# A change to a kernel

A Trainium2 kernel in raw Bass for eight cores. Each change is traced through the code before it is run; then its result is given, and at the end why.

## The inputs

From the reference program:

~~~python
kernel_name = 'mk_early_fusion_embed_d2_tok_img1024_r4_cbd2b0'
~~~

The reference program's inputs, by name, type and shape, before any split over the cores:

~~~text
x: float32 [4, 3, 224, 224]
x_txt: int32 [4, 512]
mask_BS_i1_0: int32 [4, 512]
L0_tok_weight: float32 [256, 768]
L0_tok_class_token: float32 [1, 1, 256]
L0_tok_pos_embedding: float32 [1, 1, 256]
L0_txt_emb: float32 [28, 256]
L0_txt_pca_lookup: float32 [28, 20]
L0_txt_proj_w: float32 [20, 256]
L0_txt_proj_b: float32 [256]
L0_txt_fus_w: float32 [512, 256]
L0_txt_fus_b: float32 [256]
L0_txt_ln_g: float32 [256]
L0_txt_ln_b: float32 [256]
L0_attn_Wqkv: float32 [256, 768]
L0_attn_Wproj: float32 [256, 256]
L0_attn_lambda_q1: float32 [128]
L0_attn_lambda_k1: float32 [128]
L0_attn_lambda_q2: float32 [128]
L0_attn_lambda_k2: float32 [128]
L0_ffn_w_gate: float32 [1024, 256]
L0_ffn_w_up: float32 [1024, 256]
L0_ffn_w_down: float32 [256, 1024]
L1_attn_Wq: float32 [16, 256, 64]
L1_attn_bq: float32 [16, 64]
L1_attn_Wk: float32 [16, 256, 64]
L1_attn_bk: float32 [16, 64]
L1_attn_Wv: float32 [16, 256, 64]
L1_attn_bv: float32 [16, 64]
L1_attn_Wc: float32 [1024, 256]
L1_attn_bc: float32 [256]
L1_ffn_norm1_w: float32 [256]
L1_ffn_w1: float32 [1024, 256]
L1_ffn_act_scale: float32 [1]
L1_ffn_act_bias: float32 [1]
L1_ffn_norm2_w: float32 [1024]
L1_ffn_w2: float32 [256, 1024]
~~~

## The kernel

This version passes the check below. Parts that the changes do not touch are left out, as marked.

~~~python
from contextlib import ExitStack
import concourse.bass as bass
from concourse import mybir
F32 = mybir.dt.float32
BF16 = mybir.dt.bfloat16
F32R = mybir.dt.float32r
I32 = mybir.dt.int32
ALU = mybir.AluOpType
ACT = mybir.ActivationFunctionType
AX = mybir.AxisListType
P = 128
NCORES = 8
# ... lines 13 to 21 left out
NT = -(-T // P)
TP = NT * P
TAIL = T - (NT - 1) * P
TILES = NT
D = 256
DC = D // P
# ... lines 28 to 32 left out
OWN = P // 2
OWN_TAIL = (TAIL + 1) // 2
OWN_T = (NT - 1) * OWN + OWN_TAIL
OTHER_T = T - OWN_T
OWN_TILES = -(-OWN_T // P)
class Kernel:
    def __init__(self, nc, args, out, ctx):
# ... lines 40 to 49 left out
        self.hown = self.sb(ctx, "h_own", [P, OWN_TILES, D], F32)
# ... lines 51 to 79 left out
    def place_parts(self):
        ctx, self.stage = self.ctx, "all_"
        self.wq_parts, self.wk_parts = [[self.sb(ctx, f"{w}_{n}", [P, 2, DC, 2, DK], F32) for n in PARTS] for w in ("wq", "wk")]
        self.perm, self.sel = self.sb(ctx, "perm", [P, 2, P], F32), self.sb(ctx, "sel", [P, OWN], F32)
        self.later = self.sb(ctx, "later", [P, 2, P], BF16)
        self.n1, self.n2, self.sab = self.sb(ctx, "n1", [P, D], F32), self.sb(ctx, "n2", [P, FF], F32), self.sb(ctx, "sab", [P, 2], F32)
    def weight_parts(self, eng, m, s_upper, before, s_rest):
        both = ((self.wq, self.wq_parts), (self.wk, self.wk_parts))
        for w, parts in both:
            upper_part(eng, parts[0][:, m % 2, :, :, :], w[:, :, 2 * m:2 * m + 2, :]).then_inc(s_upper, 1)
        eng.wait_ge(s_upper, before + 2)
        for w, parts in both:
            rest_part(eng, parts[1][:, m % 2, :, :, :], w[:, :, 2 * m:2 * m + 2, :], parts[0][:, m % 2, :, :, :]).then_inc(s_rest, 1)
# ... lines 93 to 125 left out
WEIGHTS = ["L0_tok_weight", "L0_ffn_w_gate", "L0_ffn_w_up", "L0_ffn_w_down", "L1_ffn_w1", "L1_ffn_w2"]
# ... lines 127 to 166 left out
        q, kk, both = slice(0, 4), slice(4, 5), slice(0, 5)
# ... lines 168 to 185 left out
class Front:
    def __init__(self, k, heads, ctx):
        k.stage = "front_"
        rows = [k.a[n].shape[0] // P for n in WEIGHTS]
        cols = [k.a[n].shape[1] for n in WEIGHTS]
        self.rows, self.cols = rows, cols
        self.x = k.sb(ctx, "x", [P, HALF * PATCH], F32)
        self.w = [k.sb(ctx, f"w{i}", [P, rows[i], cols[i]], F32) for i in range(6)]
        self.tern = [k.sb(ctx, f"tern{i}", [P, rows[i], cols[i] + (P // 2 - PX_BLOCK if i == TOK else 0)], BF16) for i in range(6)]
# ... lines 195 to 205 left out
def stage_embed(k, front):
# ... lines 207 to 210 left out
    with ExitStack() as ctx:
# ... lines 212 to 262 left out
        s_len, s_rlen, s_fp, s_fu, s_own = sem("window_lengths"), sem("lengths_inverted"), sem("fused_pe"), sem("fused_ready"), sem("own_part")
# ... lines 264 to 268 left out
        with nc.Block() as block:
# ... lines 270 to 288 left out
            def _(pool):
# ... lines 290 to 312 left out
                pool.tensor_scalar(one_pass(oh[:, LEAD:LEAD + TXT]), ids[:, :], io_f[:, 0:1], None, ALU.is_equal).then_inc(s_tx, 1)
# ... lines 314 to 318 left out
                pool.tensor_tensor(one_pass(win[:, LEAD:LEAD + TXT]), mk[:, :], moh[:, 2:TXT + 2], ALU.add).then_inc(s_win, 1)
# ... lines 320 to 328 left out
            def _(act):
# ... lines 330 to 347 left out
                act.activation(embT[:, :, :], ps_tab[:, 0:DC * VOC].rearrange("p (c v) -> p c v", c=DC), ACT.Copy).then_inc(s_tbl, 1)
                act.activation(projT[:, :, :], ps_tab[:, 64:64 + DC * 20].rearrange("p (c v) -> p c v", c=DC), ACT.Copy).then_inc(s_tbl, 1)
                act.activation(pcaT[:, :], ps_tab[0:20, 128:128 + VOC], ACT.Copy).then_inc(s_tbl, 1)
# ... lines 351 to 354 left out
                act.activation(pp[:, :], ps_o[0:20, 0, 0:D], ACT.Copy).then_inc(s_tbl, 1)
# ... lines 356 to 358 left out
                act.activation(one_pass(tab1[0][:, :]), ps_o[0:VOC, 1, 0:D], ACT.Copy).then_inc(s_tbl, 1)
                act.wait_ge(s_trt, 4)
                act.activation(one_pass(tab2[0][:, :]), ps_tab[0:VOC, 0:D], ACT.Copy).then_inc(s_tbl, 1)
                def tok_out(g):
                    act.wait_ge(s_tr, g + 1)
                    act.activation(tokT[:, 4 * g:4 * g + 4, :], ps_t[:, g % 2, :].rearrange("p (a c) -> p a c", c=D), ACT.Copy).then_inc(s_ev, 1)
                for g in range(2):
                    tok_out(g)
                for t in range(NX):
                    act.wait_ge(s_fp, t + 1)
                    act.activation(fused[:, t, :], ps_o[:, t % 2, 0:D], ACT.Copy).then_inc(s_own, 1)
# ... lines 370 to 376 left out
            def _(dve):
# ... lines 378 to 418 left out
                for n, (tab, made) in enumerate(((tab1, ps_o[0:VOC, 1, 0:D]), (tab2, ps_tab[0:VOC, 0:D]))):
                    dve.wait_ge(s_tbl, 5 + n)
                    rest_part(dve, tab[1][:, :], made, tab[0][:, :]).then_inc(s_tbr, 1)
# ... lines 422 to 429 left out
                for t in range(NX):
                    dve.wait_ge(s_own, t + 1)
# ... lines 432 to 468 left out
            def _(pe):
# ... lines 470 to 518 left out
                def text(t):
                    if t >= 2:
                        pe.wait_ge(s_fu, t - 1)
                    for words, tab, cols in ((oh, tab1, slice(0, D)), (win, tab2, slice(D, 2 * D))):
                        for n, part in enumerate(tab):
                            last = pe.matmul(ps_o[:, t % 2, cols], one_pass(words[:, P * t:P * (t + 1)]), one_pass(part[:, :]), start=(n == 0), stop=(n == 1))
# ... lines 525 to 550 left out
def weight_unit(dve, k, front, which, ps_sum, s_tot, s_unit):
    lo, hi = which[0], which[-1] + 1
    dve.wait_ge(s_tot, 1)
    for i in which:
        dve.tensor_scalar(k.unit[:, i:i + 1], ps_sum[:, i:i + 1], 1.0 / (front.rows[i] * P * front.cols[i]), QEPS,
# ... lines 556 to 596 left out
PIECES = sorted(((j, q, n, B_AT[u] + c) for u, t in enumerate(B_TILES) for j, q, n, c in t), key=lambda x: (x[1] >= 512, x[0]))
# ... lines 598 to 607 left out
def stage_qkv(k, front):
# ... lines 609 to 611 left out
    with ExitStack() as ctx:
# ... lines 613 to 616 left out
        xn, xT, o = sb("xn", [P, TILES, D]), sb("xT", [P, 2, D]), sb("o", [P, TILES, 768])
# ... lines 618 to 623 left out
        s_xn, s_tr, s_xT, s_mm, s_oq, s_okv = sem("normed"), sem("turned"), sem("xT_ready"), sem("projected"), sem("q_out"), sem("kv_out")
# ... lines 625 to 637 left out
        with nc.Block() as block:
# ... lines 639 to 680 left out
            def _(act):
                norm_root(act, k, TILES, mv, sd, s_st, s_sd)
                def x_out(t):
# ... lines 684 to 686 left out
                    act.activation(xT[:, t % 2, :], ps_x[:, t % 2, 0:D], ACT.Copy).then_inc(s_xT, 1)
# ... lines 688 to 691 left out
                def weights_out(n):
                    act.wait_ge(s_wt, n + 1)
                    act.activation(jobs[n][2], ps_w[:, n % 2, :], ACT.Copy).then_inc(s_wev[0], 1)
# ... lines 695 to 697 left out
                for t in range(TILES):
# ... lines 699 to 701 left out
                    act.activation(o[:, t, 0:512], ps_q[:, t % 2, :], ACT.Copy).then_inc(s_oq, 1)
# ... lines 703 to 707 left out
            def _(pe):
                pe.matmul(ps_sum[:, FFN_WEIGHTS[0]:6], k.onesf[:, :], front.asum[:, FFN_WEIGHTS[0]:6], start=True, stop=True).then_inc(s_tot, 1)
                pe.wait_ge(front.s_wqkv, 16)
                def turn(t):
                    pe.wait_ge(s_xn, t + 1)
                    if t >= 2:
                        pe.wait_ge(s_xT, t - 1)
# ... lines 715 to 717 left out
                def project(t):
                    pe.wait_ge(s_xT, t + 1)
# ... lines 720 to 724 left out
                    for c in range(DC):
                        pe.matmul(ps_q[:, t % 2, :], xT[:, t % 2, c * P:(c + 1) * P], wqkv[:, c, 0:512], start=(c == 0), stop=(c == DC - 1))
                    for c in range(DC):
                        last = pe.matmul(ps_kv[:, t % 2, 0:256], xT[:, t % 2, c * P:(c + 1) * P], wqkv[:, c, 512:768], start=(c == 0), stop=(c == DC - 1))
# ... lines 729 to 744 left out
def stage_heads(k, front):
    nc, a = k.nc, k.a
    k.stage = "heads_"
    with ExitStack() as ctx:
# ... lines 749 to 779 left out
        with nc.Block() as block:
# ... lines 781 to 788 left out
            def _(pool):
# ... lines 790 to 801 left out
                def period(g):
                    s = g % 2
                    if 1 <= g <= NG:
                        pool.wait_ge(s_exp, 20 * g)
                        for piece in DIAGONAL:
                            _, _, cols, at = PIECES[piece]
                            block = e[:, 1 - s, :, at:at + min(P, cols)]
                            pool.affine_select(out=block, in_=block, compare_op=ALU.is_ge, fill=0.0, base=0,
                                               pattern=[[0, QH], [1, min(P, cols)]], channel_multiplier=-1).then_inc(s_sel, 1)
# ... lines 811 to 823 left out
            def _(act):
                def q_out(n, r):
                    act.wait_ge(s_Q, n + 1)
                    act.activation(qT[0:96, r, :], psQ[0:96, 0:TP], ACT.Copy).then_inc(s_qT, 1)
                def m_out(n, r):
                    act.wait_ge(s_M, n + 1)
                    act.activation(qT[96:98, r, 0:T + 1], psMb[96:98, 0:T + 1], ACT.Copy).then_inc(s_mT, 1)
# ... lines 831 to 854 left out
            def _(dve):
# ... lines 856 to 875 left out
                def maxima(n, s, between):
                    if n == 0:
                        dve.wait_ge(front.s_mask, 2)
                    for u, tile in enumerate(A_TILES):
                        dve.wait_ge(s_A, AU * n + u + 1)
                        for i, k0, cols, at in tile:
                            rows, bank = Q_ROWS[i], (AU * n + u) % 3
                            scores, far = psA[0:rows, bank, at:at + cols], mpart[0:rows, s, i % 2:i % 2 + 1]
                            if k0 + cols < Q_END[i]:
                                last = dve.tensor_reduce(far, scores, AX.X, ALU.max, negate=True)
                            else:
# ... lines 887 to 889 left out
                                last = dve.tensor_tensor_reduce(masked[0:rows, M_AT[i]:M_AT[i] + cols], scores, mask[0:rows, end - cols:end], -1.0, far if k0 else 3e38,
# ... lines 891 to 950 left out
            def _(pe):
# ... lines 952 to 971 left out
                def a_tile(n, r, s, u):
# ... lines 973 to 977 left out
                    for i, k0, cols, at in A_TILES[u]:
                        rows = Q_ROWS[i]
                        last = pe.matmul(psA[0:rows, bank, at:at + cols], qT[0:96, r, Q_AT[i]:Q_AT[i] + rows], kT[0:96, s, k0:k0 + cols],
                                         start=True, stop=True)
                    last.then_inc(s_A, 1)
                def scores_b(n, r, s, u):
# ... lines 984 to 987 left out
                    for j, q0, cols, at in B_TILES[u]:
                        last = pe.matmul(psB[:, (r + u) % 2, at:at + cols], kT[:, s, j * P:(j + 1) * P], qT[:, r, q0:q0 + cols],
                                         start=True, stop=True)
                    last.then_inc(s_B, 1)
                def pv(g, s, piece):
                    j, q0, cols, at = PIECES[piece]
# ... lines 994 to 998 left out
                    if q0 == j * P:
                        pe.wait_ge(s_sel, NT * g + DIAGONAL.index(piece) + 1)
                    bank, c0 = q0 // 512, q0 % 512
                    final = piece == len(PIECES) - 1 or PIECES[piece + 1][1] // 512 != bank
                    for r in range(QH):
                        last = pe.matmul(psO[32 * r:32 * r + 32, bank, c0:c0 + cols], v[:, s, j, :], e[:, s, r, at:at + cols],
# ... lines 1005 to 1060 left out
def stage_proj(k):
    nc, a = k.nc, k.a
    k.stage = "proj_"
    with ExitStack() as ctx:
# ... lines 1065 to 1073 left out
        s_T, s_aT, s_Y, s_yT = sem("turned"), [sem(f"aT_ready{c}") for c in range(DC)], sem("projected"), [sem(f"yT_ready{c}") for c in range(DC)]
# ... lines 1075 to 1080 left out
        with nc.Block() as block:
# ... lines 1082 to 1101 left out
            def _(dve):
                def slot_masks():
# ... lines 1104 to 1106 left out
                    dve.tensor_scalar(k.perm[:, :, :], k.slot_row[:, :, :], row_f[:, 0:1], None, ALU.is_equal).then_inc(s_perm, 1)
                    for n in range(2):
                        dve.tensor_scalar(k.later[:, n, :], k.slot_row[:, n, :], k.slot_col[:, n:n + 1], NEG, ALU.is_lt, ALU.mult).then_inc(s_later, 1)
                    dve.memset(k.sel[:, :], 0.0).then_inc(s_later, 1)
                    dve.wait_ge(s_later, 3)
                    dve.wait_ge(s_perm, 1)
                    dve.tensor_copy(k.sel[:, 0:OWN_TAIL], k.perm[:, 1, 0:OWN_TAIL]).then_inc(s_perm, 1)
# ... lines 1114 to 1128 left out
            def _(act):
                act.wait_ge(s_T, 1)
                act.activation(aT[:, 0, :].rearrange("p (two n) -> p two n", two=2), psT[:, 0:2, 0:TP // 2], ACT.Copy).then_inc(s_aT[0], 1)
                for c in range(DC):
                    act.wait_ge(s_Y, 2 * c + 2)
                    act.activation(yT[:, c, 512:T], psY[:, 2 * c + 1, 0:T - 512], ACT.Copy).then_inc(s_yT[c], 1)
                for t in range(TILES):
                    act.wait_ge(s_zt, t + 1)
                    act.activation(zT[:, t, :], psT[:, t % 4, 0:D], ACT.Copy).then_inc(s_zT, 1)
# ... lines 1138 to 1140 left out
            def _(pe):
# ... lines 1142 to 1146 left out
                for m in range(DC):
                    for i, (q0, q1) in enumerate(Y_PIECES):
                        for c in range(DC):
                            pe.wait_ge(s_aT[c], 1)
                            last = pe.matmul(psY[:, 2 * m + i, 0:q1 - q0], wp[:, c, m * P:(m + 1) * P], aT[:, c, q0:q1],
# ... lines 1152 to 1174 left out
def stage_ffn(k, second):
    nc, a = k.nc, k.a
    k.stage = "ffn1_" if second else "ffn0_"
    h, TL = (k.hown, OWN_TILES) if second else (k.h, TILES)
    with ExitStack() as ctx:
# ... lines 1180 to 1187 left out
        xT = sb("xT", [P, 2, D], BF16)
# ... lines 1189 to 1209 left out
        s_xh, s_ss, s_xr, s_xq = sem("normed"), sem("squares"), sem("rounded"), sem("xq_ready")
        s_magic = sem("magic")
        s_xt, s_xT, s_G, s_sg, s_hm = sem("x_turned"), sem("xT_ready"), sem("products"), sem("gate_ready"), sem("hidden_ready")
# ... lines 1213 to 1217 left out
        with nc.Block() as block:
# ... lines 1219 to 1226 left out
            def _(dve):
# ... lines 1228 to 1272 left out
                def rounded(t):
                    if t == 0 or not second and t < TL:
                        dve.tensor_scalar(xh[:, t, :], xh[:, t, :], inv[:, t:t + 1], MAGIC, ALU.mult, ALU.add).then_inc(s_xr if t else s_x0, 1)
# ... lines 1276 to 1278 left out
                def hidden(t, s):
                    for half in range(2):
                        cols = slice(512 * half, 512 * half + 512)
                        if second:
# ... lines 1283 to 1285 left out
                            dve.scalar_tensor_tensor(out=v0[:, s, cols], in0=sg[:, half, :], scalar=sab[:, 0:1], in1=sg[:, half, :],
                                                     op0=ALU.mult, op1=ALU.mult).then_inc(s_v0, 1)
                            dve.wait_ge(s_v0, 2 * t + half + 1)
                            dve.scalar_tensor_tensor(out=hm[:, s, cols], in0=v0[:, s, cols], scalar=sab[:, 1:2], in1=n2[:, cols],
                                                     op0=ALU.add, op1=ALU.mult).then_inc(s_hm, 1)
                        else:
                            dve.wait_ge(s_sg, 2 * t + half + 1)
                            dve.wait_ge(s_G, 2 * t + half + 1)
                            dve.tensor_tensor(hm[:, s, cols], sg[:, half, :], psU[:, half, :], ALU.mult).then_inc(s_hm, 1)
# ... lines 1295 to 1319 left out
                def last_hidden():
# ... lines 1321 to 1323 left out
                    for half in range(2):
                        cols = slice(512 * half, 512 * half + 512)
                        dve.wait_ge(s_hr, n + half + 1)
                        dve.tensor_scalar(hq[:, n % 2, cols], hr[:, n % 2, cols], -MAGIC, None, ALU.add).then_inc(s_hq, 1)
# ... lines 1328 to 1357 left out
            def _(act):
                magic = uc[:, 1:2]
                def round_up(b):
                    act.wait_ge(s_magic, 1)
                    act.wait_ge(s_sm, 1 + 9 * (b + 1))
                    for t in range(1, TL):
                        act.activation(xh[:, t, :], xh[:, t, :], ACT.Identity, bias=magic, scale=inv[:, t:t + 1]).then_inc(s_xr, 1)
                func = ACT.Relu if second else ACT.Silu
                def x_out(t, s):
# ... lines 1367 to 1369 left out
                    act.activation(xT[:, s, :], psX[:, 0:D], ACT.Copy).then_inc(s_xT, 1)
# ... lines 1371 to 1382 left out
                def rounding(t, s):
# ... lines 1384 to 1386 left out
                    for cols in HALVES if t == LAST else (slice(0, FF),):
                        act.activation(hr[:, s, cols], hm[:, s, cols], ACT.Identity, bias=magic[:, 0:1], scale=col[:, s, 6:7]).then_inc(s_hr, 1)
                def h_out(t, s):
                    if t < LAST:
                        act.wait_ge(s_ht, t + 1)
                        act.activation(hT[:, s, :], psH[:, :], ACT.Copy).then_inc(s_hT, 1)
                        return
                    for half, ps_ in enumerate((psH, psX)):
                        act.wait_ge(s_ht, t + half + 1)
                        act.activation(hT[:, s, HALVES[half]], ps_[:, 0:512], ACT.Copy).then_inc(s_hT, 1)
# ... lines 1397 to 1435 left out
            def _(pool):
# ... lines 1437 to 1439 left out
                def token_out(t):
                    if t < TL:
                        pool.wait_ge(s_xr, t)
# ... lines 1443 to 1455 left out
            def _(pe):
                def turn_x(t, s):
                    pe.wait_ge(s_xq, t + 1)
                    pe.wait_ge(s_xT, t)
# ... lines 1460 to 1462 left out
                def up(t, s):
                    pe.wait_ge(s_xT, t + 1)
                    for half in range(2):
# ... lines 1466 to 1469 left out
                        for w_, ps_ in ((firstT, psG), (upT, psU)):
                            if w_ is None:
                                continue
                            for c in range(DC):
                                last = pe.matmul(ps_[:, (2 * t + half) % G_BANKS, :], xT[:, s, c * P:(c + 1) * P], w_[:, c, 512 * half:512 * half + 512],
# ... lines 1475 to 1515 left out
PARTS = ("upper", "rest")
def one_pass(x):
    return x.bitcast(F32R)
def upper_part(eng, out, x):
    return eng.tensor_copy(one_pass(out), x)
def rest_part(eng, out, x, upper):
    return eng.tensor_tensor(one_pass(out), x, upper, ALU.subtract)
PAIRS = 8
DK = 64
KW = [T - P * j for j in range(NT)]
K_ROWS = [P] * (NT - 1) + [TAIL]
Q_OWN = [OWN_T - OWN * j for j in range(NT)]
SLOTS = [(OWN, OWN)] * (NT - 1) + [(OWN_TAIL, TAIL - OWN_TAIL)]
BANK = 512
ORDER = "S0 q V0 V1 S1 k S2 S3 K v S4 V2 S5 V3 V4 V5 R W".split()
FIRST_ORDER = "S0 q S1 k S2 S3 K S4 S5 v R".split()
LAST_ORDER = "S0 u V0 S1 V1 V2 S2 S3 W L0 V3 V4 V5 L1 S4 L2 L3 S5 W+ L4 L5 W++".split()
def period_steps(it):
    if it in (0, PAIRS - 1):
        return FIRST_ORDER if it == 0 else LAST_ORDER
    return [what for what in ORDER if what != "v" or it < PAIRS - 2]
S_BANK = [(0, 2), (0, 2), (0, 1), (2, 3), (0, 1), (2, 3)]
S_FREE = [0, 2, 3, 4, 6, 8]
NQ = 2 * OWN_T
SPLIT_PIECES = [((0, OWN_T + 1), (OWN_T + 1, NQ - OWN_T - 1)),
                ((OWN, Q_OWN[1] + 1), (OWN_T + OWN - 1, Q_OWN[1] + 1))]
MASKS = [((0, 0, OWN), (OWN_T, OWN, 1), (OWN_T + 1, OWN + 1, OWN - 1)),
         ((0, 0, OWN), (Q_OWN[1], None, 1), (Q_OWN[1] + 1, None, 1), (Q_OWN[1] + 2, OWN, OWN))]
MASKS += [((0, 0, n0), (Q_OWN[j], n0, n1)) for j, (n0, n1) in enumerate(SLOTS) if j >= len(MASKS)]
WIDTH = [KW[j] + 2 * (j == 1) for j in range(NT)]
K_AT = [sum(WIDTH[:j]) for j in range(NT)]
E_AT = [sum(Q_OWN[:j]) for j in range(NT)]
E_COLS = max(E_AT[j] + WIDTH[j] for j in range(NT))
SPLIT_KEYS = len(SPLIT_PIECES) * P
assert all(n % 2 == 0 and q0 % 2 == 0 for pieces in SPLIT_PIECES for q0, n in pieces)
def scores_at(j):
    return BANK - SPLIT_PIECES[j][0][1] if j < len(SPLIT_PIECES) else 0
def stage_attn1(k, heads):
    nc, a = k.nc, k.a
    k.stage = "attn1_"
    with ExitStack() as ctx:
        sb = lambda n, s, t=F32: k.sb(ctx, n, s, t)
        sem = lambda n: k.sem(ctx, n)
        rstd = sb("rstd", [P, TILES])
        xn = k.att
        HALF_T = OWN_T + OWN_T % 2
        room = heads.raw[:, :, :, :, :].rearrange("p g c t d -> p (g c t d)")
        xT = room[:, 0:DC * TP].rearrange("p (c n) -> p c n", c=DC)
        q = room[:, DC * TP:DC * TP + 2 * NQ].rearrange("p (s n) -> p s n", s=2)
        kk = room[:, DC * TP + 2 * NQ:DC * TP + 2 * NQ + 2 * T].rearrange("p (s n) -> p s n", s=2)
        q_parts, k_parts = [sb(f"q_{n}", [P, 2, NQ]) for n in PARTS], [sb(f"k_{n}", [P, 2, SPLIT_KEYS]) for n in PARTS]
        mask, masked = sb("mask", [P, sum(WIDTH)], BF16), sb("masked_scores", [P, 4, WIDTH[0]])
        x_parts = [sb(f"xT_{n}", [P, DC, TP]) for n in PARTS]
        wq_parts, wk_parts = k.wq_parts, k.wk_parts
        wv, wc, bq, bk, bv, bc = k.wv, k.wc, k.bq, k.bk, k.bv, k.bc
        perm, sel, later = k.perm, k.sel, k.later
        v, vp = sb("v", [P, 2, NT, P]), sb("vp", [P, 2, NT, DK])
        vl = xn[:, 0:NT // 2, :].rearrange("p a n -> p (a n)").rearrange("p (hh t d) -> p hh t d", hh=2, d=DK)
        negm, sums, rs = sb("negm", [P, 2, 12]), sb("sums", [P, 2, 12]), sb("rs", [P, 2, 12])
        e = sb("e", [P, 2, 2, E_COLS])
        hT = sb("hT", [P, 2, OWN_TILES * P])
        psS = k.ps(ctx, "psS", [P, 4 * BANK], F32)
        psO = k.ps(ctx, "psO", [P, BANK], F32)
        psP = k.ps(ctx, "psP", [P, 2 * BANK], F32)
        psL = k.ps(ctx, "psL", [P, BANK], F32)
        s_rcl, s_vl, s_pvl = sem("last_recips"), sem("last_vp_ready"), sem("last_pv")
        s_rs, s_init, s_mask = sem("rstd"), sem("constants"), sem("mask_ready")
        s_wu, s_wr, s_xu, s_xr, s_qu, s_qr, s_ku, s_kr = [sem(n) for n in ("w_upper_ready", "w_rest_ready", "xT_upper_ready", "xT_rest_ready",
                                                                  "q_upper_ready", "q_rest_ready", "k_upper_ready", "k_rest_ready")]
        s_xn, s_tr, s_xT, s_pick, s_own = sem("normed"), sem("turned"), sem("xT_ready"), sem("own_picked"), sem("own_copied")
        s_q, s_k, s_v, s_qo, s_ko, s_vo = sem("q_made"), sem("k_made"), sem("v_made"), sem("q_out"), sem("k_out"), sem("v_out")
        s_S, s_max, s_exp, s_rcp, s_vp = sem("scores"), sem("maxima"), sem("exps"), sem("recips"), sem("vp_ready")
        s_pv, s_hT, s_W, s_h = sem("pv"), sem("hT_ready"), sem("out_projected"), sem("h_added")
        def has(it, what):
            of = it + 1 if what in ("q", "k", "K", "v") else it - 1 if what[0] == "V" else of_out(it, what) if what[0] == "W" else it
            return 0 <= of < PAIRS
        def of_out(it, what):
            return it - 2 + what.count("+")
        def steps():
            for it in range(-1, PAIRS):
                for what in period_steps(it):
# ... lines 1597 to 1602 stand in the diff
            @block.sync
            def _(sp):
                k.load_ffn1(sp)
            @block.gpsimd
            def _(pool):
                pool.memset(hT[:, :, OWN_T:OWN_TILES * P], 0.0).then_inc(s_init, 1)
                pool.memset(sums[:, :, :], 1.0).then_inc(s_init, 1)
                pool.memset(rs[:, :, :], 0.0).then_inc(s_init, 1)
                pool.memset(mask[:, :], 0.0).then_inc(s_init, 1)
                pool.wait_ge(s_init, 4)
                for j in range(NT):
                    for a0, c0, n in MASKS[j]:
                        n = min(n, WIDTH[j] - a0)
                        part = mask[:, K_AT[j] + a0:K_AT[j] + a0 + n]
                        if c0 is None:
                            pool.memset(part, NEG).then_inc(s_mask, 1)
                        else:
                            pool.tensor_copy(part, k.later[:, j // (NT - 1), c0:c0 + n]).then_inc(s_mask, 1)
                def rests(m):
                    s = m % 2
                    if m:
                        pool.wait_ge(s_qu, m + 1)
                        rest_part(pool, q_parts[1][:, s, :], q[:, s, :], q_parts[0][:, s, :]).then_inc(s_qr, 1)
                    pool.wait_ge(s_ku, m + 1)
                    rest_part(pool, k_parts[1][:, s, :], kk[:, s, 0:SPLIT_KEYS], k_parts[0][:, s, :]).then_inc(s_kr, 1)
                rests(0)
                pool.wait_ge(s_own, 1)
                pool.tensor_tensor(k.hown[:, :, :], k.hown[:, :, :], bc[:, :].unsqueeze(1).to_broadcast([P, OWN_TILES, D]), ALU.add).then_inc(s_h, 1)
                for m in range(PAIRS - 1):
                    s = m % 2
                    rests(m + 1)
                    if m + 2 < PAIRS:
                        pool.wait_ge(s_k, m + 1)
                        k.weight_parts(pool, m + 2, s_wu, 2 * m, s_wr)
                    pool.wait_ge(s_vo, m + 1)
                    pool.wait_ge(s_rcp, m + 1)
                    if m >= 1:
                        pool.wait_ge(s_pv, m)
                    for hh in range(2):
                        ins = pool.tensor_tensor(vp[:, hh, :, :], v[:, s, :, hh * DK:(hh + 1) * DK],
                                                 rs[:, s, :].rearrange("p (j two) -> p two j", two=2)[:, hh, :].unsqueeze(2).to_broadcast([P, NT, DK]),
                                                 ALU.mult)
                    ins.then_inc(s_vp, 1)
                s = (PAIRS - 1) % 2
                pool.wait_ge(s_vo, PAIRS)
                for j in range(NT):
                    pool.wait_ge(s_rcl, j + 1)
                    pool.tensor_tensor(vl[:, :, j, :], v[:, s, j, :].rearrange("p (hh d) -> p hh d", hh=2),
                                       rs[:, s, 2 * j:2 * j + 2].unsqueeze(2).to_broadcast([P, 2, DK]), ALU.mult).then_inc(s_vl, 1)
            @block.scalar
# ... lines 1653 to 1660 stand in the diff
                    if what[0] == "S":
                        j = int(what[1])
                        rows, w = K_ROWS[j], WIDTH[j]
                        for hh in range(2):
                            u = 2 * j + hh
                            act.wait_ge(s_max, 12 * it + u + 1)
                            if j == 0 and hh == 0 and it >= 2:
                                act.wait_ge(s_pv, it - 1)
                            if j > 0:
                                act.wait_ge(s_exp, 12 * it + u - 1)
                            act.activation(e[0:rows, s, hh, E_AT[j]:E_AT[j] + w], masked[0:rows, u % 4, 0:w], ACT.Exp,
                                           bias=negm[0:rows, s, u:u + 1], scale=-1.0, accum_out=sums[0:rows, s, u:u + 1]).then_inc(s_exp, 1)
                    elif what == "k":
                        m = it + 1
                        act.wait_ge(s_k, m + 1)
                        made = psP[:, made_at:made_at + T] if m else psS[:, 2 * BANK + made_at:2 * BANK + made_at + T]
                        act.activation(kk[:, 1 - s, :], made, ACT.Identity, bias=bk[:, m:m + 1]).then_inc(s_ko, 1)
                    elif what == "V5":
                        act.wait_ge(s_pv, it)
                        if it >= 3:
                            act.wait_ge(s_W, it - 2)
                        act.activation(hT[:, 1 - s, 0:OWN_T], psO[:, 0:OWN_T], ACT.Copy).then_inc(s_hT, 1)
                    elif what == "L5":
                        act.wait_ge(s_pvl, 1)
                        act.wait_ge(s_W, it - 1)
                        act.activation(hT[:, s, 0:OWN_T], psL[:, 0:OWN_T], ACT.Copy).then_inc(s_hT, 1)
            @block.vector
            def _(dve):
                dve.reciprocal(rstd[:, :], k.sd[:, :]).then_inc(s_rs, 1)
                dve.wait_ge(s_rs, 1)
                for t in range(TILES):
                    dve.tensor_scalar(xn[:, t, :], k.h[:, t, :], k.mv[:, t, 0:1], rstd[:, t:t + 1], ALU.subtract, ALU.mult).then_inc(s_xn, 1)
# ... lines 1693 to 1703 stand in the diff
                    s = it % 2
                    o = 1 - s
                    m = it + 1
                    if what[0] == "S":
                        j = int(what[1])
                        rows, w = K_ROWS[j], WIDTH[j]
                        for hh in range(2):
                            u, b0 = 2 * j + hh, BANK * S_BANK[j][hh] + scores_at(j)
                            dve.wait_ge(s_S, 6 * it + j + 1)
                            if 12 * it + u >= 4:
                                dve.wait_ge(s_exp, 12 * it + u - 3)
                            dve.tensor_tensor_reduce(masked[0:rows, u % 4, 0:w], psS[0:rows, b0:b0 + w], mask[0:rows, K_AT[j]:K_AT[j] + w], -1.0, 3e38,
                                                     ALU.add, ALU.min, negm[0:rows, s, u:u + 1]).then_inc(s_max, 1)
                    elif what == "q":
                        dve.wait_ge(s_q, m + 1)
                        full = (NT - 1) * OWN
                        out = q[:, o, 0:2 * OWN_T].rearrange("p (two n) -> p two n", two=2)
                        dve.tensor_scalar(out[:, :, 0:full].rearrange("p two (c n) -> p two c n", n=OWN),
                                          psP[:, made_at:made_at + 2 * full].rearrange("p (c two n) -> p two c n", two=2, n=OWN),
                                          bq[:, m:m + 1], DK ** -0.5, ALU.add, ALU.mult)
                        dve.tensor_scalar(out[:, :, full:OWN_T], psP[:, made_at + 2 * full:made_at + 2 * OWN_T].rearrange("p (two n) -> p two n", two=2),
                                          bq[:, m:m + 1], DK ** -0.5, ALU.add, ALU.mult).then_inc(s_qo, 1)
                    elif what == "k":
                        dve.wait_ge(s_qo, m + 1)
                        upper_part(dve, q_parts[0][:, o, :], q[:, o, :]).then_inc(s_qu, 1)
                        if m == 0:
# ... lines 1730 to 1735 stand in the diff
                        if what == "u":
                            m = it
                        dve.wait_ge(s_v, m + 1)
                        if m >= 2:
                            dve.wait_ge(s_vp, m - 1)
                        dve.tensor_tensor(v[:, m % 2, :, :], psP[:, 0:TP].rearrange("p (c n) -> p c n", n=P),
                                          bv[:, m * P:(m + 1) * P].unsqueeze(1).to_broadcast([P, NT, P]), ALU.add).then_inc(s_vo, 1)
                    elif what == "R":
                        dve.wait_ge(s_exp, 12 * it + 12)
                        if it >= 2:
                            dve.wait_ge(s_vp, it - 1)
                        dve.reciprocal(rs[:, s, :], sums[:, s, :]).then_inc(s_rcp, 1)
                    elif what[0] == "L":
                        j = int(what[1])
                        dve.wait_ge(s_exp, 12 * it + 2 * j + 2)
                        if j == 0:
                            dve.wait_ge(s_vp, it - 1)
                        dve.reciprocal(rs[:, s, 2 * j:2 * j + 2], sums[:, s, 2 * j:2 * j + 2]).then_inc(s_rcl, 1)
                    elif what[0] == "W":
                        p = of_out(it, what)
                        dve.wait_ge(s_W, p + 1)
                        dve.wait_ge(s_h, p + 1)
                        dve.tensor_tensor(k.hown[:, :, :], k.hown[:, :, :], psP[:, 0:OWN_TILES * D].rearrange("p (c n) -> p c n", n=D), ALU.add).then_inc(s_h, 1)
            @block.tensor
            def _(pe):
                for t in range(TILES):
                    pe.wait_ge(s_xn, t + 1)
                    if t >= 4:
                        pe.wait_ge(s_xT, t - 3)
                    order = perm[:, t // (NT - 1), :]
# ... lines 1766 to 1778 stand in the diff
                        pe.wait_ge(s_kr, it + 1)
                        if it == 0:
                            pe.wait_ge(s_own, 1)
                    if 12 * it + S_FREE[j] > 0:
                        pe.wait_ge(s_max, 12 * it + S_FREE[j])
                    rows, keys = K_ROWS[j], slice(j * P, j * P + K_ROWS[j])
                    dims = [slice(DK * hh, DK * hh + DK) for hh in range(2)]
                    at = [BANK * S_BANK[j][hh] + scores_at(j) for hh in range(2)]
                    if j < len(SPLIT_PIECES):
                        for b, (q0, n) in enumerate(SPLIT_PIECES[j]):
                            for i, (ki, qi) in enumerate(TERMS):
                                for hh in range(2):
                                    a0 = at[hh] + b * SPLIT_PIECES[j][0][1]
                                    last = pe.matmul(psS[:, a0:a0 + n], one_pass(k_parts[ki][dims[hh], s, keys]), one_pass(q_parts[qi][dims[hh], s, q0:q0 + n]),
                                                     start=(i == 0), stop=(i == len(TERMS) - 1))
                    else:
                        for hh in range(2):
                            last = pe.matmul(psS[0:rows, at[hh]:at[hh] + 2 * Q_OWN[j]], kk[dims[hh], s, keys],
                                             q[dims[hh], s, :].rearrange("p (two n) -> p two n", two=2)[:, :, OWN * j:OWN_T], start=True, stop=True)
                    last.then_inc(s_S, 1)
                def project(it, s, what):
                    m = it if what == "u" else it + 1
                    if what == "u":
                        pe.wait_ge(s_h, m - 1)
                        pe.wait_ge(s_ko, m + 1)
                    elif what == "q":
                        if has(it - 1, "W"):
                            pe.wait_ge(s_h, it - 1)
                        elif m >= 1:
                            pe.wait_ge(s_vo, m)
                    elif what == "k":
                        if m:
                            pe.wait_ge(s_qo, m + 1)
                    elif m:
                        pe.wait_ge(s_ko, m + 1)
                    else:
                        pe.wait_ge(s_qo, 1)
                    ps = psS[:, 2 * BANK:] if what == "k" and m == 0 else psP
                    if what in "qk":
                        w_parts = wq_parts if what == "q" else wk_parts
                        if m >= 2:
# ... lines 1820 to 1825 stand in the diff
                        last.then_inc(s_q if what == "q" else s_k, 1)
                    else:
                        for t in range(NT):
                            for c in range(DC):
                                last = pe.matmul(psP[:, t * P:(t + 1) * P], xT[:, c, t * P:(t + 1) * P], w_pair(wv, c, m),
                                                 start=(c == 0), stop=(c == DC - 1))
                        last.then_inc(s_v, 1)
                def pv(it, s, j):
                    if j == 0:
                        pe.wait_ge(s_vp, it)
                        if it >= 2:
                            pe.wait_ge(s_hT, it - 1)
                    rows = K_ROWS[j]
                    for hh in range(2):
                        last = pe.matmul(psO[DK * hh:DK * hh + DK, OWN * j:OWN_T], vp[0:rows, hh, j, :], e[0:rows, s, hh, E_AT[j]:E_AT[j] + Q_OWN[j]],
                                         start=(j == 0), stop=(j == NT - 1))
                    if j == NT - 1:
                        last.then_inc(s_pv, 1)
                def last_pv(s, j):
                    pe.wait_ge(s_vl, j + 1)
                    rows = K_ROWS[j]
                    for hh in range(2):
                        last = pe.matmul(psL[DK * hh:DK * hh + DK, OWN * j:OWN_T], vl[0:rows, hh, j, :], e[0:rows, s, hh, E_AT[j]:E_AT[j] + Q_OWN[j]],
                                         start=(j == 0), stop=(j == NT - 1))
                    if j == NT - 1:
                        last.then_inc(s_pvl, 1)
                def out(it, p):
                    pe.wait_ge(s_hT, p + 1)
                    if it < PAIRS - 2:
                        pe.wait_ge(s_vo, it + 2)
                    elif it == PAIRS - 2:
                        pe.wait_ge(s_ko, it + 2)
                    else:
                        pe.wait_ge(s_vo, PAIRS)
                        pe.wait_ge(s_h, p + 1)
                    for c in range(OWN_TILES):
                        last = pe.matmul(psP[:, c * D:(c + 1) * D], hT[:, p % 2, c * P:(c + 1) * P], wc[:, p, :], start=True, stop=True)
                    last.then_inc(s_W, 1)
                for it, what in steps():
                    s = it % 2
                    if what[0] == "S":
# ... lines 1867 to 1872 stand in the diff
                        last_pv(s, int(what[1]))
                    elif what[0] == "W":
                        out(it, of_out(it, what))
def early_fusion_kernel(nc, args, out):
    with ExitStack() as ctx:
        k = Kernel(nc, args, out, ctx)
        heads = RawHeads(k, ctx)
        with ExitStack() as first:
            front = Front(k, heads, first)
            stage_embed(k, front)
            stage_qkv(k, front)
        k.place_attn1()
        stage_heads(k, heads)
        k.clear_semaphores()
        k.place_parts()
        stage_proj(k)
        stage_ffn0(k)
        stage_attn1(k, heads)
        stage_ffn1(k)
PER_BATCH = ("x", "x_txt", "mask_BS_i1_0")
def slot_positions(parity):
    import numpy as _np
    own, other = _np.arange(parity, P, 2), _np.arange(1 - parity, P, 2)
    last = [t for t in own if t < TAIL] + [TAIL - 1] * parity + [t for t in other if t < TAIL - parity]
    nowhere = [2 * P] * (P - TAIL)
    return _np.array([list(own) + list(other), list(last) + nowhere], dtype=_np.float32)
def kernel(**inputs):
    import numpy as _np
    import concourse.bacc as _bacc
    from concourse import mybir as _mybir
    from concourse.bass_utils import run_bass_kernel_spmd as _run
    nc = _bacc.Bacc("TRN2", target_bir_lowering=False, num_devices=1)
    arrays = [{} for _ in range(NCORES)]
    args = {}
    inputs["slot_positions"] = None
    for name, value in inputs.items():
        for core in range(NCORES):
            if name == "slot_positions":
                a = slot_positions(core % 2)
            elif name in PER_BATCH:
                a = _np.ascontiguousarray(value[core // 2:core // 2 + 1])
            else:
                a = _np.ascontiguousarray(value)
            arrays[core][f"in_{name}"] = a
        args[name] = nc.dram_tensor(f"in_{name}", a.shape, _mybir.dt.from_np(a.dtype), kind="ExternalInput").ap()
    out = nc.dram_tensor("out_0", (OWN_TILES * P, D), F32, kind="ExternalOutput").ap()
    early_fusion_kernel(nc, args, out)
    r = _run(nc, arrays, core_ids=list(range(NCORES)))
    joined = _np.empty((BATCH, T, D), dtype=_np.float32)
    for core in range(NCORES):
        parity = core % 2
        rows = joined[core // 2, parity::2]
        rows[:, :] = r.results[core]["out_0"][0:rows.shape[0]]
    return joined
~~~

## The check

Each version is built for the chip and then run in the instruction-level simulator with its race detector on. The run must end, and the outputs must be finite and agree with the reference within bounds. A version can fail by a data race, a semaphore race, a deadlock, NaN or inf, wrong values, a read of memory that it has not written, or a refusal by the build. The simulator fills memory that was never written with NaN and refuses most reads of bytes that still belong to an earlier tile. The race detector takes semaphore waits and drains, with what follows from them, as order. Queue order serves between TensorE's matmuls and transposes, except in the row-tile case below; on another engine it does not order a compute instruction's write after an earlier compute instruction's read, whatever the distance. It also counts as data races, when nothing orders them, two engines on one PSUM bank and 32-partition quadrant, reads included; two matmuls from different row tiles of one tiling mode into one bank and quadrant; and two Pool instructions in which different Q7 cores both read or both write the same 16 partitions, the cores being counted from each operand's start partition. A wait on an engine's compute instruction covers its earlier compute instructions. Most reads of SBUF or PSUM bytes last written under another tensor's name are refused, padding included.

## Change 1, to the kernel above

~~~diff
--- before.py
+++ after.py
@@ -1597,6 +1597,8 @@
                     if has(it, what):
                         yield it, what
         made_at = BANK - HALF_T
+        def turned(t):
+            return psS[:, t % 4 * BANK:t % 4 * BANK + D].rearrange("p (c n) -> p c n", c=DC)
         def w_pair(w, c, m):
             return w[:, c, 2 * m:2 * m + 2, :].rearrange("p h d -> p (h d)")
         with nc.Block() as block:
@@ -1653,8 +1655,8 @@
             def _(act):
                 for t in range(TILES):
                     act.wait_ge(s_tr, t + 1)
-                    act.activation(xT[:, :, t * P:(t + 1) * P],
-                                   psS[:, t % 4 * BANK:t % 4 * BANK + D].rearrange("p (c n) -> p c n", c=DC), ACT.Copy).then_inc(s_xT, 1)
+                    act.activation(one_pass(x_parts[0][:, :, t * P:(t + 1) * P]), turned(t), ACT.Copy)
+                    act.activation(xT[:, :, t * P:(t + 1) * P], turned(t), ACT.Copy).then_inc(s_xT, 1)
                 act.wait_ge(s_init, 4)
                 for it, what in steps():
                     s = it % 2
@@ -1693,11 +1695,7 @@
                 for t in range(TILES):
                     cols = slice(t * P, (t + 1) * P)
                     dve.wait_ge(s_xT, t + 1)
-                    upper_part(dve, x_parts[0][:, :, cols], xT[:, :, cols]).then_inc(s_xu, 1)
-                    dve.wait_ge(s_xu, t + 1)
                     rest_part(dve, x_parts[1][:, :, cols], xT[:, :, cols], x_parts[0][:, :, cols]).then_inc(s_xr, 1)
-                dve.wait_ge(s_pick, 1)
-                dve.tensor_copy(k.hown[:, :, :], psS[:, 0:OWN_TILES * D].rearrange("p (c n) -> p c n", n=D)).then_inc(s_own, 1)
                 dve.wait_ge(s_init, 4)
                 dve.wait_ge(s_mask, sum(len(parts) for parts in MASKS))
                 for it, what in steps():
@@ -1730,6 +1728,9 @@
                             dve.wait_ge(s_qu, 1)
                             rest_part(dve, q_parts[1][:, o, :], q[:, o, :], q_parts[0][:, o, :]).then_inc(s_qr, 1)
                     elif what == "K":
+                        if m == 0:
+                            dve.wait_ge(s_pick, 1)
+                            dve.tensor_copy(k.hown[:, :, :], psS[:, 0:OWN_TILES * D].rearrange("p (c n) -> p c n", n=D)).then_inc(s_own, 1)
                         dve.wait_ge(s_ko, m + 1)
                         upper_part(dve, k_parts[0][:, o, :], kk[:, o, 0:SPLIT_KEYS]).then_inc(s_ku, 1)
                     elif what in ("v", "u"):
@@ -1766,13 +1767,13 @@
                     for c in range(DC):
                         last = pe.matmul(psS[:, t % 4 * BANK + c * P:t % 4 * BANK + (c + 1) * P], xn[:, t, c * P:(c + 1) * P], order, start=True, stop=True)
                     last.then_inc(s_tr, 1)
-                pe.wait_ge(s_xT, TILES)
-                for t in range(TILES):
-                    chosen = sel[:, :] if t == NT - 1 else perm[:, 0, 0:OWN]
-                    last = pe.matmul(psS[OWN * (t % 2):OWN * (t % 2) + OWN, t // 2 * D:t // 2 * D + D], chosen, k.h[:, t, :], start=True, stop=True)
-                last.then_inc(s_pick, 1)
                 pe.wait_ge(s_init, 4)
-                pe.wait_ge(s_xr, TILES)
+                def pick():
+                    pe.wait_ge(s_xT, TILES)
+                    for t in range(TILES):
+                        chosen = sel[:, :] if t == NT - 1 else perm[:, 0, 0:OWN]
+                        last = pe.matmul(psS[OWN * (t % 2):OWN * (t % 2) + OWN, t // 2 * D:t // 2 * D + D], chosen, k.h[:, t, :], start=True, stop=True)
+                    last.then_inc(s_pick, 1)
                 def scores(it, s, j):
                     if j == 0:
                         pe.wait_ge(s_qr, it + 1)
@@ -1820,6 +1821,9 @@
                             pe.wait_ge(s_wr, 2 * m - 2)
                         terms = [(w_parts[wi], x_parts[xi], c) for wi, xi in TERMS for c in range(DC)]
                         for q0, n in ((0, HALF_T), (HALF_T, NQ - HALF_T)):
+                            if m == 0:
+                                pe.wait_ge(s_xr, TILES if q0 else -(-HALF_T // P) + (what == "k"))
+                                pe.wait_ge(s_xT, TILES if q0 else -(-HALF_T // P) + (what == "k"))
                             for i, (w_, x_, c) in enumerate(terms):
                                 last = pe.matmul(ps[:, made_at + q0:made_at + q0 + n], one_pass(w_[:, m % 2, c, :, :].rearrange("p h d -> p (h d)")), one_pass(x_[:, c, q0:q0 + n]),
                                                  start=(i == 0), stop=(i == len(terms) - 1))
@@ -1867,6 +1871,8 @@
                         scores(it, s, int(what[1]))
                     elif what in ("q", "k", "v", "u"):
                         project(it, 1 - s, what)
+                        if what == "k" and it < 0:
+                            pick()
                     elif what[0] == "V":
                         pv(it, 1 - s, int(what[1]))
                     elif what[0] == "L":
~~~

### Trace

1. Hunks in order.
   - A helper `turned(t)` gives the psS view of bank t%4, D columns.
   - On act, each tile gets two activations: one into x_parts[0] as F32R without an increment, then one into xT with s_xT.
   - On dve, `upper_part` with s_xu is gone and `rest_part` stays. The hown copy with its s_pick wait leaves the prologue.
   - On dve, that copy now stands in step "K" when m == 0.
   - On pe, the pick matmuls (psS banks 0 and 1) become a function `pick()`, and `pe.wait_ge(s_xr, TILES)` is dropped.
   - In `project`, pieces with m == 0 wait on s_xr and s_xT by count.
   - In the pe loop, `pick()` is called after "k" when it < 0.

2. Sizes. `ORDER` has S0 to S5 and K_ROWS has NT entries, so NT = TILES = 6 and TP = 768. With OWN = 64, OWN_T = 320 + OWN_TAIL lies in 321..384, and HALF_T in 322..384. T itself is in left-out lines. -(-HALF_T // 128) = 3 over the whole range. made_at = 512 - HALF_T, so piece one of q or k ends exactly at a bank's end and piece two starts the next bank.

3. Who writes x_parts[0] now? `act.activation(one_pass(x_parts[0][:, :, t * P:(t + 1) * P]), turned(t), ACT.Copy)` covers both chunks and all 128 columns for t = 0..5, all 768 columns. The output goes from ScalarE to SBUF with a PSUM source, which is legal. F32R output from ACT.Copy already stands in stage_embed as `act.activation(one_pass(tab1[0][:, :]), ...)`, so operand form and rounding have a passing use. NQ is at most 768, so no read leaves the written columns.

4. Is the unsignalled first activation ordered before its readers? The next act instruction carries s_xT, and by the check's rule a wait on it covers act's earlier instructions. Dve does `dve.wait_ge(s_xT, t + 1)` and then reads xT and x_parts[0] of tile t. Trip 0 waits 1, trip 3 waits 4, trip 5 waits 6. The former wait on s_xu protected only dve's own write, which no longer exists. No printed line waits on s_xu, so nothing starves. Rest is xT minus upper, and xT is a plain copy of the same psS words, so the split still sums to xT.

5. Psum reuse during turning. Pe at t = 4 writes bank 0 after s_xT >= 1, and t = 5 writes bank 1 after s_xT >= 2. Each count is posted by the second activation, so both reads of the bank are covered. Dve's rest reads SBUF only. Act alone reads these banks, hence no reader pair collides.

6. Steps for it = -1. `period_steps(-1)` gives ORDER. `has` lets through q, k, K, v only: of = 0 for those, -1 for S and R, -2 for V and -3 for W. Pe therefore runs turn 0..5, the s_init wait, q, k, pick, v. Dve runs rests 0..5, the s_init and s_mask waits, q, k, K, v.

7. q with m = 0. The piece q0 = 0 reads x_parts columns 0..HALF_T-1, tiles 0, 1, 2. It waits s_xr >= 3 and s_xT >= 3, covering x_parts[1] from dve and x_parts[0] from act. The second piece has q0 = HALF_T, nonzero, and waits 6 and 6. Its last column is at most 767, in tile 5. The output is psP banks 0 and 1, which nobody else touches yet in this block.

8. k with m = 0 goes to psS banks 2 and 3. Were their old contents still being read? Tile 2 used bank 2, tile 3 used bank 3, and act's reads ended by s_xT 3 and 4. Pe has already seen 6 in q, and k's own waits are 4 and then 6. The conditional parses as `TILES if q0 else (3 + (what == "k"))`, an integer at most 6, so no count is unreachable.

9. v with m = 0 reads xT of all tiles without a wait of its own on s_xT. Pe passed s_xT >= 6 in q's second piece. It writes psP after `pe.wait_ge(s_qo, 1)`, posted by dve's second read of psP, which covers the first.

10. pick. `psS[OWN * (t % 2):..., t // 2 * D:...]` gives t = 0 columns 0..255 on partitions 0..63, t = 3 columns 256..511 on partitions 64..127, and t = 5 columns 512..767. Those are banks 0 and 1. Turned tiles 4 and 5 lived there, and `pe.wait_ge(s_xT, TILES)` closes act's reads. Meanwhile act may be reading k out of banks 2 and 3, which are other banks. All six matmuls contract over 128 rows, so there are no differing row tiles. Each has start and stop, and the cleared has_written bits leave data untouched, as the Trainium skill's PSUM page says, so one pick does not spoil a neighbour's 256 columns.

11. Dve at K: `dve.wait_ge(s_pick, 1)`, then a read of psS 0:768 in banks 0 and 1. Which pe write to those banks comes next? S0 of it = 0. Its printed waits are `pe.wait_ge(s_kr, it + 1)` and, for it == 0, `pe.wait_ge(s_own, 1)`. The hown copy posts s_own, so overwriting comes after the read.

12. S0 also writes banks 2 and 3, where act read k. Is that read closed? s_kr 1 comes from pool after s_ku 1, which dve posts after `dve.wait_ge(s_ko, m + 1)`, act's read. The chain holds.

13. Does the later copy make a cycle? Pool's path is init and masks, then rests(0) waiting s_ku 1, then s_own 1. Dve's K needs s_pick (pe after q and k, which need s_xr 6, from dve's prologue, and s_init 4, from pool's first memsets), then s_ko (act after s_k 1). Pe waits on nothing from K before posting s_pick; it next waits s_qo 1, which dve posts before K. Act reaches "k" after s_init 4 and s_k 1. No wait points backwards.

14. hown users. Pool adds bc only after s_own >= 1, and dve's W waits s_h. The copy is still the first write in this stage, before any of these. k.h is read by pick somewhat later, but no printed instruction in this block writes k.h, perm or sel. The destinations of `k.load_ffn1(sp)` are left out.

15. xn is aliased by vl, written only in pool's tail after s_vo 8, long after the turns. Removing the s_xr wait before scores leaves later projections covered by q's wait of 6 on the same queue.

16. Weighing: no data race, unreachable count or unwritten read appeared. The riskiest new access is dve's late read of psS banks 0 and 1 against S0's matmuls, closed by `pe.wait_ge(s_own, 1)`. Next is the F32R write on act, closed by the s_xT increment behind it. The forecast is that the version passes.

Verdict before the run: it passes the check (chance of passing: 92 in 100).

### Result

The version passed the check. It also gave the right result on a Trainium2 chip.

## Why change 1 passed

A near version failed with a data race:

~~~text
PsumBankConflict: PSUM bank conflict (core 0): DVE READ(attn1_psS) and the earlier Activation READ(attn1_psS) both use PSUM bank 0, partitions 0-31, and nothing orders them: the earlier instruction is Activation instruction #333 and engine DVE is only synchronized with Activation instructions through #332.
Prior Instruction I-5303 : ACT Activation out=[dt.float32@raw_raw_set:[[4608, 128], [768, 2], [1, 128]]] in=[dt.float32@attn1_psS_set:[[2048, 128], [1, 256]], 0, 1, 0] func=ActivationFunctionType.Copy  update:S[attn1_xT_ready]++1
[cut]
~~~

From that version to this one:

~~~diff
--- before.py
+++ after.py
@@ -1656,5 +1656,5 @@
                 for t in range(TILES):
                     act.wait_ge(s_tr, t + 1)
-                    act.activation(one_pass(x_parts[0][:, :, t * P:(t + 1) * P]), turned(t), ACT.Copy).then_inc(s_xu, 1)
+                    act.activation(one_pass(x_parts[0][:, :, t * P:(t + 1) * P]), turned(t), ACT.Copy)
                     act.activation(xT[:, :, t * P:(t + 1) * P], turned(t), ACT.Copy).then_inc(s_xT, 1)
                 act.wait_ge(s_init, 4)
@@ -1695,6 +1695,6 @@
                 for t in range(TILES):
                     cols = slice(t * P, (t + 1) * P)
-                    dve.wait_ge(s_xu, t + 1)
-                    rest_part(dve, x_parts[1][:, :, cols], turned(t), x_parts[0][:, :, cols]).then_inc(s_xr, 1)
+                    dve.wait_ge(s_xT, t + 1)
+                    rest_part(dve, x_parts[1][:, :, cols], xT[:, :, cols], x_parts[0][:, :, cols]).then_inc(s_xr, 1)
                 dve.wait_ge(s_init, 4)
                 dve.wait_ge(s_mask, sum(len(parts) for parts in MASKS))
@@ -1764,5 +1764,4 @@
                     if t >= 4:
                         pe.wait_ge(s_xT, t - 3)
-                        pe.wait_ge(s_xr, t - 3)
                     order = perm[:, t // (NT - 1), :]
                     for c in range(DC):
~~~

The place most easily broken is the turned tile in psS. Act now reads each bank twice, through two activations on `turned(t)`, and dve must form the rest from the same values.

The passing version makes dve run `dve.wait_ge(s_xT, t + 1)` and then `rest_part` on `xT[:, :, cols]`, which lies in SBUF. During the turning, act is therefore the only reader of those banks. The wait also covers the activation into `x_parts[0]` that has no increment, since it stands earlier on act.

The near version waited on `s_xu`, posted by the first activation, and then read `turned(t)` on dve. The message shows the result: DVE is synchronized only through Activation #332, while #333, whose update is `attn1_xT_ready`, reads bank 0, partitions 0-31. #332 is likely the `x_parts[0]` activation of the same tile.

The deciding rule is in the message and on the Trainium skill's PSUM page: two engines on one bank and quadrant collide, even when both only read.

The moved hown copy is held too. It reads psS after `dve.wait_ge(s_pick, 1)`, and S0 of it = 0 writes there only after `pe.wait_ge(s_own, 1)`.

The trace in hindsight. The forecast was right. Step 5 decided it: "Dve's rest reads SBUF only. Act alone reads these banks". Step 4 closed the activation without an increment.

Recounted: NT = 6, HALF_T in 322..384, 3 tiles for q's first piece and 4 for k's, 6 for both second pieces, and banks 0 and 1 for pick. All agree.

Step 11's list of S0's printed waits is incomplete, since `pe.wait_ge(s_qr, it + 1)` stands there too; the closing wait on s_own is right. Step 16 ranked the hown read above the turned-tile read where the near version failed.

T, and the destinations of `k.load_ffn1(sp)` in step 14, rested on left-out lines. The simulator pass settles the ordering doubts for the checker; the right result on the chip is a separate run.

To carry over. When a PSUM tile gains a second read and a per-tile semaphore is moved or dropped, check that another engine touching that bank waits for the last of the reads, or reads an SBUF copy instead.
